# A change to a kernel

A Trainium2 kernel in raw Bass. Each change is traced through the code before it is run; then its result is given, and at the end why.

## The inputs

From the reference program:

~~~python
kernel_name = 'mk_adaln_attn_ffn_d2_seqx_r4_6bc801'
~~~

The reference program's inputs, by name, type and shape:

~~~text
x: float32 [2, 1024, 256]
itok_B_0_6: int32 [2]
itok_B_0_7: int32 [2]
itok_Sx32_0_1023: int32 [1024, 32]
condB_uprev: float32 [2]
itok_B_0_8: int32 [2]
mask_SxS_bk0: bool [1024, 1024]
mask_Sx32_bk1: bool [1024, 32]
L0_cond_down_w: float32 [8, 256, 128]
L0_cond_down_b: float32 [8, 128]
L0_cond_up_w: float32 [8, 128, 256]
L0_cond_up_b: float32 [8, 256]
L0_cond_ln_g: float32 [8, 256]
L0_cond_ln_b: float32 [8, 256]
L0_attn_key: float32 [4, 256, 256]
L0_attn_value: float32 [4, 256, 256]
L0_attn_time_maa_x: float32 [256]
L0_attn_time_maa_w: float32 [256]
L0_attn_time_maa_k: float32 [256]
L0_attn_time_maa_v: float32 [256]
L0_attn_time_maa_r: float32 [256]
L0_attn_time_maa_w1: float32 [256, 128]
L0_attn_time_maa_w2: float32 [4, 32, 256]
L0_attn_time_decay: float32 [256]
L0_attn_time_decay_w1: float32 [256, 64]
L0_attn_time_decay_w2: float32 [64, 256]
L0_attn_time_faaaa: float32 [4, 64]
L0_attn_W_r: float32 [256, 256]
L0_attn_W_k: float32 [256, 256]
L0_attn_W_v: float32 [256, 256]
L0_attn_W_o: float32 [256, 256]
L0_attn_ln_w: float32 [256]
L0_attn_ln_b: float32 [256]
L0_cond2_W1: float32 [256, 1024]
L0_cond2_b1: float32 [1024]
L0_cond2_W2: float32 [1024, 192]
L0_cond2_b2: float32 [192]
L0_cond2_We: float32 [8, 1024, 64]
L0_cond2_be: float32 [8, 64]
L0_ffn_Wg: float32 [256, 8]
L0_ffn_W1: float32 [8, 256, 1024]
L0_ffn_b1: float32 [8, 1024]
L0_ffn_W2: float32 [8, 1024, 256]
L0_ffn_b2: float32 [8, 256]
L1_cond_Wq: float32 [256, 256]
L1_cond_bq: float32 [256]
L1_cond_Wk: float32 [256, 256]
L1_cond_bk: float32 [256]
L1_cond_Wv: float32 [256, 256]
L1_cond_bv: float32 [256]
L1_cond_Wo: float32 [256, 256]
L1_cond_bo: float32 [256]
L1_attn_Wq: float32 [256, 16, 64]
L1_attn_Wk: float32 [256, 16, 64]
L1_attn_Wv: float32 [256, 16, 64]
L1_attn_Wo: float32 [16, 64, 256]
L1_cond2_W1: float32 [10, 256, 64]
L1_cond2_b1: float32 [10, 64]
L1_cond2_W2: float32 [10, 64, 256]
L1_cond2_b2: float32 [10, 256]
L1_cond2_gamma: float32 [10, 256]
L1_cond2_beta: float32 [10, 256]
L1_ffn_W_r: float32 [256, 256]
L1_ffn_W_k: float32 [256, 256]
L1_ffn_W_v: float32 [256, 256]
L1_ffn_mu_r: float32 [256]
L1_ffn_mu_k: float32 [256]
~~~

## The kernel

This version passes the check below. Parts that the changes do not touch are left out, as marked.

~~~python
from contextlib import ExitStack
import numpy as np
import concourse.bass as bass
from concourse import mybir
F32 = mybir.dt.float32
BF16 = mybir.dt.bfloat16
I32 = mybir.dt.int32
U32 = mybir.dt.uint32
U8 = mybir.dt.uint8
ALU = mybir.AluOpType
ACT = mybir.ActivationFunctionType
AX = mybir.AxisListType
P = 128
B = 2
S = 1024
D = 256
N = B * S
NT = N // P
TB_ = S // P
E = 8
FH = 1024
CAP = 512
ENG = ("pe", "act", "dve", "pool", "sp")
class Prog:
    def __init__(self, nc, ctx):
        self.nc, self.ctx = nc, ctx
        self.q = {e: [] for e in ENG}
        self.n = {}
        self.seen = {e: {} for e in ENG}
        self.sem = {}
        self.k = 0
        self.bar = []
        self.phase("p0")
    def new_sem(self, name):
        self.k += 1
        s = self.ctx.enter_context(self.nc.semaphore(f"{name}_{self.k}"))
        self.n[s] = 0
        return s
    def phase(self, name):
        for e in ("pe", "act", "dve", "pool"):
            self.sem[e] = self.new_sem(f"{name}_{e}")
    def wait(self, e, *hs):
        for h in hs:
            if h is None:
                continue
            if isinstance(h, list):
                self.wait(e, *h)
                continue
            s, v = h
            if self.seen[e].get(s, 0) < v:
                self.seen[e][s] = v
                self.q[e].append(lambda eng, s=s, v=v: eng.wait_ge(s, v))
    def op(self, e, fn, *waits, inc=True):
        self.wait(e, *waits)
        if not inc:
            self.q[e].append(lambda eng: fn(eng))
            return None
        s = self.sem[e]
        self.n[s] += 1
        self.q[e].append(lambda eng, s=s: fn(eng).then_inc(s, 1))
        return (s, self.n[s])
    def dma(self, e, sem, fn, *waits):
        self.wait(e, *waits)
        self.n[sem] += 16
        self.q[e].append(lambda eng, s=sem: fn(eng).then_inc(s, 16))
        return (sem, self.n[sem])
    def barrier(self, name):
        last = [(self.sem[e], self.n[self.sem[e]]) for e in ("pe", "act", "dve", "pool")]
        last = [h for h in last if h[1]]
        self.bar = last
        for e in ("pe", "act", "dve", "pool"):
            self.wait(e, *last)
        self.phase(name)
        return last
class Arena:
    def __init__(self, t, size):
        self.t, self.size, self.lo, self.hi = t, size, 0, size
    def up(self, n, dt=F32):
        a, self.lo = self.lo, self.lo + n
        assert self.lo <= self.hi, (self.lo, self.hi)
        v = self.t[:, a:a + n]
        return v if dt == F32 else v.bitcast(dt)
    def down(self, n):
        self.hi -= n
        assert self.lo <= self.hi, (self.lo, self.hi)
        return self.t[:, self.hi:self.hi + n]
CV = ["maa_x", "maa_w", "maa_k", "maa_v", "maa_r", "decay", "faaaa", "ln_w", "ln_b", "bq", "bk", "mu_r", "mu_k", "bo"]
CIDX = {n: 2 * i for i, n in enumerate(CV)}
CB1 = 2 * len(CV)
NCV = CB1 + 8 + 64
def build(nc, a, out, dbg=None):
    with ExitStack() as ctx:
        pr = Prog(nc, ctx)
        op, dma = pr.op, pr.dma
        WORDS = 52600
        arena = Arena(ctx.enter_context(nc.sbuf_tensor("arena", [P, WORDS], F32)), WORDS)
        PS = ctx.enter_context(nc.psum_tensor("PS", [P, 8, 512], F32))
        bank_free = [[] for _ in range(8)]
        bank_at = [0]
        def bank():
            i = bank_at[0]
            bank_at[0] = (i + 1) % 8
            return i, bank_free[i]
        def mm(out_, lhsT, rhs, start, stop, waits=(), inc=None):
            return op("pe", lambda e: e.matmul(out_, lhsT, rhs, start=start, stop=stop), *waits,
                      inc=stop if inc is None else inc)
        ident = arena.up(P)
# ... lines 108 to 111 left out
        X = arena.up(NT * D).rearrange("p (t c) -> p t c", t=NT)
# ... lines 113 to 117 left out
        def cv(name, c):
            i = CIDX[name] + c
            return cvec[:, i:i + 1]
# ... lines 121 to 127 left out
        def load_id(i, n):
            def f(e):
                regs[i] = e.value_load(ids[0:1, i:i + 1], min_val=0, max_val=n - 1)
            pr.wait("sp", h_ids)
            pr.q["sp"].append(f)
        def load(sem, dst, src, *waits):
            return dma("sp", sem, lambda e: e.dma_start(dst, src), *waits)
        def load_by(sem, dst, src_of, i, *waits):
            return dma("sp", sem, lambda e: e.dma_start(dst, src_of(regs[i])), *waits)
        def kmaj(name, c=2):
            return a[name].rearrange("(c p) n -> p c n", c=c)
        base0 = arena.lo
        Xg = nc.dram_tensor("xg", (2 * E * CAP, D), F32, kind="Internal").ap()
        Ye = nc.dram_tensor("ye", (E * CAP, D), F32, kind="Internal").ap()
        s_x = pr.new_sem("s_x")
        def adapter(tag, bi, K, n_ids, idx0, down, down_b, up, up_b, gb, srcT, dstT, waits, wb):
            sem = pr.new_sem("s_ad")
            wd, wu, small, bub, zT, xb, y, st = wb
            load_id(idx0 + bi, n_ids)
            load_by(sem, wd, lambda r: a[down].rearrange("e (c p) k -> e p c k", c=2)[bass.ds(r, 1)].rearrange("e p c k -> (e p) c k"), idx0 + bi, *waits)
            load_by(sem, wu[0:K], lambda r: a[up][bass.ds(r, 1)].rearrange("e k h -> (e k) h"), idx0 + bi)
            load_by(sem, small, lambda r: a[gb][bass.ds(r, 1)].rearrange("e p c -> (e p) c"), idx0 + bi)
            h_w = load_by(sem, bub, lambda r: a[up_b][bass.ds(r, 1)].rearrange("e h -> (e h)").partition_broadcast(P), idx0 + bi)
            xs = X[:, TB_ * bi:TB_ * bi + TB_, :]
            h_xb = op("pool", lambda e: e.tensor_tensor(xb, xs, bub.unsqueeze(1).broadcast_to([P, TB_, D]), ALU.add), h_w, *waits)
            hz = []
            yield
            for n in range(2):
                i, fr = bank()
                for c in range(2):
                    h = mm(PS[0:K, i, :], wd[:, c, :], srcT[:, c, 512 * n:512 * n + 512], c == 0, c == 1, [h_w, fr, waits])
                h = op("act", lambda e, i=i, n=n: e.activation(zT[0:K, 512 * n:512 * n + 512], PS[0:K, i, :], ACT.Relu, bias=small[0:K, 4:5]), h)
                bank_free[i] = [h]
# ... lines 161 to 195 left out
        def in_turns(gens):
            out_ = [None] * len(gens)
            live = list(range(len(gens)))
            while live:
                for g in list(live):
                    v = next(gens[g], "end")
                    if v == "end":
                        live.remove(g)
                    else:
                        out_[g] = v
            return out_
        def adapter_space(K):
            return (arena.up(2 * K).rearrange("p (c k) -> p c k", c=2), arena.up(D), arena.up(8)[:, 0:5], arena.up(D),
                    arena.up(S), arena.up(TB_ * D).rearrange("p (t c) -> p t c", t=TB_),
                    arena.up(TB_ * D).rearrange("p (t c) -> p t c", t=TB_), arena.up(96))
        def to_T(src, dst, waits, eng="act"):
            last = []
            for g in range(2):
                for c in range(2):
                    i, fr = bank()
                    for j in range(4):
                        t = 4 * g + j
                        h = op("pe", lambda e, i=i, j=j, t=t, c=c: e.transpose(PS[:, i, P * j:P * j + P], src[:, t, P * c:P * c + P], ident), fr, waits, inc=(j == 3))
                    if eng == "act":
                        h = op("act", lambda e, i=i, c=c, g=g: e.copy(dst[:, c, 512 * g:512 * g + 512], PS[:, i, :]), h)
# ... lines 221 to 225 left out
        def finish():
            last = [(pr.sem[e], pr.n[pr.sem[e]]) for e in ("pe", "act", "dve", "pool") if pr.n[pr.sem[e]]] or pr.bar
            s_o = pr.new_sem("s_o")
            for b in range(B):
                h = dma("sp", s_o, lambda e, b=b: e.dma_start(out.rearrange("(t p) c -> p t c", p=P)[:, TB_ * b:TB_ * b + TB_, :], X[:, TB_ * b:TB_ * b + TB_, :]), last)
            pr.wait("sp", h)
            with nc.Block() as block:
                for name, eng in (("sync", "sp"), ("tensor", "pe"), ("scalar", "act"), ("vector", "dve"), ("gpsimd", "pool")):
                    def run(e, items=pr.q[eng]):
                        for it in items:
                            it(e)
                    {"sync": block.sync, "tensor": block.tensor, "scalar": block.scalar, "vector": block.vector, "gpsimd": block.gpsimd}[name](run)
# ... lines 238 to 264 left out
        for b in range(B):
            load_id(2 + b, E)
            load(s_wc, Wc[b][:, :, 0:192], a["L0_cond2_W2"].rearrange("(f p) n -> p f n", f=8))
            load_by(s_wc, Wc[b][:, :, 192:256], lambda r: a["L0_cond2_We"].rearrange("e (f p) n -> e p f n", f=8)[bass.ds(r, 1)].rearrange("e p f n -> (e p) f n"), 2 + b)
            load(s_wc, bc[b][:, 0:192], a["L0_cond2_b2"].partition_broadcast(P))
            load_by(s_wc, bc[b][:, 192:256], lambda r: a["L0_cond2_be"][bass.ds(r, 1)].rearrange("e n -> (e n)").partition_broadcast(P), 2 + b)
        h_wc = load(s_wc, Wg, kmaj("L0_ffn_Wg"))
        pr.barrier("b")
        arena.lo = mark2
        def full():
            return arena.up(2 * S).rearrange("p (c s) -> p c s", c=2)
# ... lines 276 to 284 left out
        KR, RR = full(), full()
        rp = full()
        Wb = arena.up(P)
        PB = arena.up(P)
        TD = arena.up(16).rearrange("p (c n) -> p c n", c=2)
        KD = [arena.up(S) for _ in range(2)]
        ATb = arena.up(14 * P)
        def flat(z):
            return z.rearrange("p c s -> p (c s)")
        RP2 = [flat(z).rearrange("p (n a h l) -> p n a h l", n=8, a=8, h=2) for z in (kT, wT)]
        AS = flat(tmp)[:, 0:14 * P].rearrange("p (q m k) -> p q m k", q=7, m=2)
        TT = [z.rearrange("p (q m n h l) -> p q m n h l", q=7, m=2, n=4, h=2) for z in (ATb, flat(rT)[:, 0:14 * P])]
        SD = [flat(xx)[:, S * j:S * j + S].rearrange("p (n j) -> p n j", n=8) for j in range(2)]
# ... lines 298 to 303 left out
        for b in range(B):
# ... lines 305 to 322 left out
            for q, (f, nm) in enumerate(((0, "w"), (1, "k"), (2, "v"), (3, "r"))):
# ... lines 324 to 357 left out
                dT = {"k": kT, "v": vT, "r": rT}[nm]
                hh = []
                for c in range(2):
                    for n in range(2):
# ... lines 362 to 366 left out
                        bank_free[i] = [h]
                        hh.append(h)
                if nm == "v":
                    for t in range(0, TB_, 2):
# ... lines 371 to 375 left out
                        bank_free[i] = [h]
                        hh.append(h)
                rd[q % 2] = [hh]
                ek[nm] = hh
            hk, hv, hr = ek["k"], ek["v"], ek["r"]
            w4, r4, k4, v4 = (z.rearrange("p c (m l) -> p (c m) l", l=16) for z in (wT, rT, kT, vT))
# ... lines 382 to 400 left out
            rp5 = rp.rearrange("p c (n a l) -> p c n a l", n=8, a=8)
            def spread(c, eng, waits):
                h = op(eng, lambda e: e.memset(RP2[c], 0.0), waits)
                hs_ = []
                for hh_ in range(2):
                    rows = slice(64 * hh_, 64 * hh_ + 64)
                    hs_.append(op("act", lambda e, rows=rows, hh_=hh_: e.copy(RP2[c][rows, :, :, hh_, :], rp5[rows, c]), h, hrp))
                return hs_
            G4, y4 = (z.rearrange("p c (m l) -> p (c m) l", l=16) for z in (Gb, yl))
            rg4 = [z.rearrange("p c (m l) -> p (c m) l", l=16) for z in (rg, kT)]
# ... lines 411 to 414 left out
            for dl in range(17):
                L = 16 - dl
                if dl < 16:
                    dst = rg4[dl % 2]
                    if dl:
                        hrg = [op(eng, lambda e, ms=ms, dl=dl, L=L, dst=dst: e.tensor_tensor(dst[:, ms, 0:L], r4[:, ms, dl:16], G4[:, ms, 0:L], ALU.mult), hG, rg_rd[dl % 2])
                               for eng, ms in (("pool", slice(96, 128)), ("dve", slice(0, 96)))]
                        if dl < 15:
                            hG = op("dve", lambda e, dl=dl, L=L: e.tensor_tensor(G4[:, :, 0:L - 1], G4[:, :, 0:L - 1], w4[:, :, dl:15], ALU.mult), hrg, hw)
# ... lines 424 to 456 left out
            def rounds(c):
# ... lines 458 to 460 left out
                def turn(q0):
# ... lines 462 to 464 left out
                    for q in range(q0, q0 + nq):
                        for m in range(2):
                            o = 256 * (q - q0) + P * m
                            h = op("pe", lambda e, q=q, m=m, o=o: e.transpose(PS[:, i, o:o + P], AS[:, q - 1, m, :], ident), fr, ha[q], inc=(q == q0 + nq - 1 and m == 1))
                    as_new.append(h)
                    o = TT[c][:, q0 - 1:q0 - 1 + nq].rearrange("p q m n h l -> p (q m n h l)")
# ... lines 471 to 505 left out
            def states(c):
                i, fr = bank()
                for n in range(8):
                    for hh_ in range(2):
                        ch = P * c + 64 * hh_
                        h = mm(PS[64 * hh_:64 * hh_ + 64, i, 64 * n:64 * n + 64], KEs[c][:, P * n + 64 * hh_:P * n + 64 * hh_ + 64], vtok[:, n, ch:ch + 64], True, True, [fr, hKE[c], hv], inc=(n == 7 and hh_ == 1))
                hs = op("dve", lambda e: e.memset(St[:, c, 0, :], 0.0), hprev)
                for n in range(7):
# ... lines 514 to 519 left out
            def outputs(c):
                for g in range(2):
                    i, fr = bank()
                    for j in range(4):
# ... lines 524 to 526 left out
                        for hh_ in range(2):
                            r_, ch = 64 * hh_, P * c + 64 * hh_
                            h = mm(PS[r_:r_ + 64, i, o + 16:o + P].rearrange("p (q l) -> p q l", l=16), vtok[:, n, ch:ch + 64], TT[c][:, :, n // 4, n % 4, hh_, :], False, True, inc=(j == 3 and hh_ == 1))
                    ys = yl[:, c, 512 * g:512 * g + 512]
                    h = op("dve", lambda e, i=i, ys=ys: e.tensor_tensor(ys, ys, PS[:, i, :], ALU.add), h, hyl)
# ... lines 532 to 549 left out
            for g in range(32):
                h = op("dve", lambda e, g=g: e.bn_aggr(mv[:, g, :], st[:, 6 * g:6 * g + 6]), h if g == 0 else None)
            h = op("dve", lambda e: e.tensor_scalar(st[:, 256:288], mv[:, :, 1], 0.00064, None, ALU.add), h)
            h = op("act", lambda e: e.activation(st[:, 288:320], st[:, 256:288], ACT.Sqrt), h)
            h = op("dve", lambda e: e.reciprocal(st[:, 320:352], st[:, 288:320]), h)
            h = op("dve", lambda e: e.tensor_tensor(yg, yg, mv[:, :, 0:1].broadcast_to([P, 32, 64]), ALU.subtract), h)
            h = op("dve", lambda e: e.tensor_tensor(yg, yg, st[:, 320:352].unsqueeze(2).broadcast_to([P, 32, 64]), ALU.mult), h)
            hyn = h
            hT_n = []
            for c in range(2):
                for g in range(2):
                    i, fr = bank()
                    for j in range(4):
                        t = 4 * g + j
                        h = op("pe", lambda e, i=i, j=j, t=t, c=c: e.transpose(PS[:, i, P * j:P * j + P], ytok[:, t, P * c:P * c + P], ident), fr, hyn, inc=(j == 3))
                    h = op("act", lambda e, i=i, c=c, g=g: e.activation(tmp[:, c, 512 * g:512 * g + 512], PS[:, i, :], ACT.Identity, bias=cv("ln_b", c), scale=cv("ln_w", c)), h, as_rd)
                    bank_free[i] = [h]
                    hT_n.append(h)
            for t in range(0, TB_, 2):
                i, fr = bank()
                for j in range(2):
                    for k in range(2):
                        h = mm(PS[:, i, D * j:D * j + D], tmp[:, k, P * (t + j):P * (t + j) + P], Wo[:, k, :], k == 0, k == 1, [fr, hT_n])
                xs = X[:, TB_ * b + t:TB_ * b + t + 2, :]
                h = op("dve", lambda e, i=i, xs=xs: e.tensor_tensor(xs, xs, PS[:, i, :].rearrange("p (a c) -> p a c", a=2), ALU.add), h)
                bank_free[i] = [h]
            hprev = [(pr.sem[e], pr.n[pr.sem[e]]) for e in ("pe", "act", "dve", "pool")]
        bar = pr.barrier("c")
        if dbg == "x0":
            return finish()
        arena.lo = base0
        CN = arena.up(4 * S).bitcast(BF16).rearrange("p (t k) -> p t k", t=TB_)
        PM = arena.up(2 * S).bitcast(U8).rearrange("p (t k) -> p t k", t=TB_)
        e_mark = arena.lo
        C1 = arena.up(NT * D).rearrange("p (t c) -> p t c", t=NT)
        c_mark = arena.lo
        b2e = arena.up(E * D)
        s_b2 = pr.new_sem("s_b2")
        h_wc = [h_wc, load(s_b2, b2e, a["L0_ffn_b2"].rearrange("e c -> (e c)").partition_broadcast(P), bar)]
        NEX = 2
        exw = [(arena.up(2 * FH).rearrange("p (c n) -> p c n", c=2), arena.up(8 * D).rearrange("p (f n) -> p f n", f=8)) for _ in range(NEX)]
        h_ex = {}
        s_ex = [pr.new_sem("s_ex") for _ in range(NEX)]
        def get_w(e_, waits=()):
            load(s_ex[e_ % NEX], exw[e_ % NEX][0], a["L0_ffn_W1"][e_].rearrange("(c p) n -> p c n", c=2), *waits)
            h_ex[e_] = load(s_ex[e_ % NEX], exw[e_ % NEX][1], a["L0_ffn_W2"][e_].rearrange("(f p) n -> p f n", f=8))
        for e_ in range(NEX):
            get_w(e_, [bar])
        zt = arena.up(2048)
        iota = arena.up(S)
        pki = arena.up(TB_ * 32).bitcast(I32).rearrange("p (t j) -> p t j", t=TB_)
        pkf = arena.up(TB_ * 32).rearrange("p (t j) -> p t j", t=TB_)
        pkm = arena.up(TB_ * 8).bitcast(U8).rearrange("p (t j) -> p t j", t=TB_)
        hit = arena.up(S // 2).bitcast(BF16)
        pkmf = arena.up(TB_ * 32).rearrange("p (t j) -> p t j", t=TB_)
        s_pk = pr.new_sem("s_pk")
        load(s_pk, iota, a["k_iota"])
        load(s_pk, pki, a["idx"].rearrange("(t p) j -> p t j", p=P))
        load(s_pk, pkm, a["imask"].rearrange("(t p) j -> p t j", p=P))
        h_pk = load(s_pk, PM, a["pmask"].rearrange("(t p) k -> p t k", p=P))
        h = op("pool", lambda e: e.tensor_copy(pkf, pki), h_pk)
        h = op("pool", lambda e: e.tensor_scalar(pkf, pkf, 1.0, None, ALU.add), h)
        h2 = op("pool", lambda e: e.tensor_copy(pkmf, pkm), h_pk)
        h = op("pool", lambda e: e.tensor_tensor(pkf, pkf, pkmf, ALU.mult), h, h2)
        h = op("pool", lambda e: e.tensor_scalar(pkf, pkf, 1.0, None, ALU.subtract), h)
        h_pkf = h
        def count(eng, t, j, h):
            col = pkf[:, t, j:j + 1]
            if j == 0:
                return op(eng, lambda e: e.tensor_scalar(CN[:, t, :], iota, col, None, ALU.is_equal), h_pkf)
            if eng == "dve":
                return op(eng, lambda e: e.scalar_tensor_tensor(out=CN[:, t, :], in0=iota, scalar=col, in1=CN[:, t, :], op0=ALU.is_equal, op1=ALU.add), h)
            h = op(eng, lambda e: e.tensor_scalar(hit, iota, col, None, ALU.is_equal), h)
            return op(eng, lambda e: e.tensor_tensor(CN[:, t, :], CN[:, t, :], hit, ALU.add), h)
        cn_h = [None] * TB_
        cn_work = {"pool": [(t, j) for t in range(2) for j in range(32)] + [(7, j) for j in range(10)],
                   "dve": [(t, j) for t in range(2, 8) for j in range(10 if t == 7 else 0, 32)]}
        LB = nc.dram_tensor("prior", (S, S), F32, kind="Internal").ap()
        lbw, lbt = zt[:, 0:S], zt[:, S:2 * S]
        s_lb = pr.new_sem("s_lb")
        h_lb = [None] * TB_
        lb_at = []
        def prior(t):
            while later:
                later.pop()()
            busy = h_lb[lb_at[-1]] if lb_at else h_zero
            lb_at.append(t)
            h = op("dve", lambda e: e.tensor_scalar(lbw, CN[:, t, :], 1.0, None, ALU.max), cn_h[t], busy)
            h = op("act", lambda e: e.activation(lbw, lbw, ACT.Ln), h)
            h2 = op("dve", lambda e: e.tensor_scalar(lbt, CN[:, t, :], 0.0, 1e30, ALU.is_equal, ALU.mult), busy)
            later.append(lambda: h_lb.__setitem__(t, load(s_lb, LB[P * t:P * t + P, :], lbt, op("dve", lambda e: e.tensor_tensor(lbt, lbt, lbw, ALU.subtract), h, h2))))
        later = []
        def pump(eng, n):
            for _ in range(min(n, len(cn_work[eng]))):
                t, j = cn_work[eng].pop(0)
                cn_h[t] = count(eng, t, j, cn_h[t])
                if eng == "dve" and j in (4, 14):
                    while later:
                        later.pop()()
                if eng == "dve" and j == 31:
                    prior(t)
        pump("pool", 18)
        h = op("dve", lambda e: e.memset(zt, 0.0))
        s_z = pr.new_sem("s_z")
        for j in range(4):
            h_zero = dma("act", s_z, lambda e, j=j: e.dma_start(Xg[1024 * j:1024 * j + 1024, :].rearrange("(p r) c -> p (r c)", p=P), zt), h)
        xT1 = [arena.up(2 * S).rearrange("p (c s) -> p c s", c=2) for _ in range(B)]
        hb = [arena.up(8 * 512).rearrange("p (f s) -> p f s", f=8) for _ in range(2)]
        hb_rd = [[], []]
        xT_h = [to_T(X[:, TB_ * b:TB_ * b + TB_, :], xT1[b], [], "dve") for b in range(B)]
        def mlp_hidden(src, s0, w, bias, func, dst, waits):
            last = None
            for f in range(8):
                i, fr = bank()
                for k in range(2):
                    h = mm(PS[:, i, :], w[:, k, P * f:P * f + P], src[:, k, s0:s0 + 512], k == 0, k == 1, [fr, waits])
                last = op("act", lambda e, i=i, f=f: e.activation(dst[:, f, :], PS[:, i, :], func, bias=cvec[:, bias + f:bias + f + 1]), h)
                bank_free[i] = [last]
            return last
        def mlp_out(src, w, bias, dst, waits, dwaits):
            hs_ = []
            for t in range(0, 4, 2):
                i, fr = bank()
                for j in range(2):
                    for f in range(8):
                        h = mm(PS[:, i, D * j:D * j + D], src[:, f, P * (t + j):P * (t + j) + P], w[:, f, :], f == 0, f == 7, [fr, waits])
                h2 = op("dve", lambda e, i=i, t=t: e.tensor_tensor(dst[:, t:t + 2, :], PS[:, i, :].rearrange("p (a c) -> p a c", a=2), bias.unsqueeze(1).broadcast_to([P, 2, D]), ALU.add), h, dwaits)
                bank_free[i] = [h2]
                hs_.append(h2)
            return h, hs_
        pend = None
        hC = []
        for q in range(5):
            pump("dve", 7)
            if q < 4:
                b, n = q // 2, q % 2
                hh = mlp_hidden(xT1[b], 512 * n, W1c, CB1, ACT.Gelu, hb[q % 2], [h_wc, xT_h[b], hb_rd[q % 2]])
            if pend is not None:
                pq, ph = pend
                hp, hs_ = mlp_out(hb[pq % 2], Wc[pq // 2], bc[pq // 2], C1[:, 4 * pq:4 * pq + 4, :], [ph], [h_wc])
                hb_rd[pq % 2] = [hp]
                hC += hs_
            pend = (q, hh) if q < 4 else None
        xr0, xr1 = (z.rearrange("p c s -> p (c s)") for z in xT1)
        hT_ = [to_T(C1[:, TB_ * b:TB_ * b + TB_, :], xT1[b], [hC], "dve") for b in range(B)]
        rt = arena.up(1600)
        at = [0]
        def ra(n):
            at[0] += n
            return rt[:, at[0] - n:at[0]]
        def v8(z):
            return z.rearrange("p (t e) -> p t e", e=8)
        PR, M8, OH, PQ = ra(128), ra(128), ra(256), ra(256)
        IX = ra(128).bitcast(U32)
        IXF = ra(32).rearrange("p (k t) -> p k t", k=2)
        BS = ra(256)
        s1, s2, wk, posk, keep, sl, tk = (ra(32).rearrange("p (k t) -> p k t", k=2) for _ in range(7))
        cnt = ra(8)
        WK = ra(32).rearrange("p (k t) -> p k t", k=2)
        SI = ra(32).bitcast(I32).rearrange("p (k t) -> p k t", k=2)
        GI = ra(32).bitcast(I32).rearrange("p (k t) -> p k t", k=2)
        i, fr = bank()
        for t in range(NT):
            for k in range(2):
                h = mm(PS[:, i, 8 * t:8 * t + 8], xT1[t // 8][:, k, P * (t % 8):P * (t % 8) + P], Wg[:, k, :], k == 0, k == 1, [fr, hT_, h_wc], inc=(t == NT - 1 and k == 1))
        LG = v8(PS[:, i, 0:128])
        def dv(fn, *w):
            return op("dve", fn, *w)
# ... lines 718 to 731 left out
        h = dv(lambda e: e.tensor_copy(IXF, v8(IX)[:, :, 0:2].rearrange("p t k -> p k t")), h3)
        iota8 = kslot[:, 0:8]
        OHv = OH.rearrange("p (k t e) -> p k t e", k=2, t=16)
        for k in range(2):
            hoh = dv(lambda e, k=k: e.tensor_tensor(OHv[:, k], iota8.unsqueeze(1).broadcast_to([P, 16, 8]), IXF[:, k, :].unsqueeze(2).broadcast_to([P, 16, 8]), ALU.is_equal), h, h_wc)
        h = dv(lambda e: e.tensor_tensor(s1[:, 0, :], M8k[:, 0, :], M8k[:, 1, :], ALU.add), h2)
        h = dv(lambda e: e.tensor_scalar(s1[:, 0, :], s1[:, 0, :], 1e-9, None, ALU.add), h)
        h = dv(lambda e: e.reciprocal(s2[:, 0, :], s1[:, 0, :]), h)
        hwk = dv(lambda e: e.tensor_tensor(wk, M8k, s2[:, 0:1, :].broadcast_to([P, 2, 16]), ALU.mult), h)
        i, fr = bank()
        h = mm(PS[:, i, 0:256], triu, OH, True, True, [fr, hoh])
        h = mm(PS[:, i, 256:512], onesm, OH, True, True)
        BSv = BS.rearrange("p (k t e) -> p k t e", k=2, t=16)
        TOT = PS[:, i, 256:512].rearrange("p (k t e) -> p k t e", k=2, t=16)
        PQv = PQ.rearrange("p (k t e) -> p k t e", k=2, t=16)
        h0_ = dv(lambda e: e.memset(BSv[:, :, 0, :], -1.0), h)
        for t in range(1, NT):
            h0_ = dv(lambda e, t=t: e.tensor_tensor(BSv[:, :, t, :], BSv[:, :, t - 1, :], TOT[:, :, t - 1, :], ALU.add), h0_)
        h1 = dv(lambda e: e.tensor_tensor(cnt, BSv[:, 0, 15, :], TOT[:, 0, 15, :], ALU.add), h0_)
        h1 = dv(lambda e: e.tensor_scalar(cnt, cnt, 1.0, float(CAP), ALU.add, ALU.min), h1)
        h2 = dv(lambda e, i=i: e.tensor_tensor(PQ, PS[:, i, 0:256], BS, ALU.add), h0_)
        bank_free[i] = [h2]
        h2 = dv(lambda e: e.tensor_tensor(PQv[:, 1], PQv[:, 1], cnt.unsqueeze(1).broadcast_to([P, 16, 8]), ALU.add), h2, h1)
        h2 = dv(lambda e: e.tensor_tensor(PQ, PQ, OH, ALU.mult), h2)
        h2 = dv(lambda e: e.tensor_reduce(posk, PQv, AX.X, ALU.add), h2)
        h3 = dv(lambda e: e.tensor_scalar(keep, posk, float(CAP), None, ALU.is_lt), h2)
        h4 = dv(lambda e: e.scalar_tensor_tensor(out=sl, in0=IXF, scalar=float(CAP), in1=posk, op0=ALU.mult, op1=ALU.add), h2)
        hWK = dv(lambda e: e.tensor_tensor(WK, wk, keep, ALU.mult), hwk, h3)
        h5 = dv(lambda e: e.tensor_tensor(sl, sl, keep, ALU.mult), h3, h4)
        hGI = dv(lambda e: e.tensor_copy(GI, sl), h5)
        trash = kslot[:, 8:24]
        h6 = dv(lambda e: e.tensor_scalar(tk, keep, -1.0, 1.0, ALU.mult, ALU.add), h3)
        for k in range(2):
            h7 = dv(lambda e, k=k: e.tensor_scalar(s1[:, k, :], trash, float(N * k), None, ALU.add), h)
        h7 = dv(lambda e: e.tensor_tensor(tk, tk, s1, ALU.mult), h6, h7)
        h7 = dv(lambda e: e.tensor_tensor(sl, sl, tk, ALU.add), h7, hGI)
        hSI = dv(lambda e: e.tensor_copy(SI, sl), h7)
        s_sc = pr.new_sem("s_sc")
        for k in range(2):
            for t in range(NT):
                h_sc = dma("pool", s_sc, lambda e, k=k, t=t: e.indirect_dma_start(
                    Xg[:, :], bass.IndirectOffsetOnAxis(ap=SI[:, k, t:t + 1].bitcast(U32), axis=0), C1[:, t, :], None), hSI, hC, h_zero)
        pump("pool", 56)
        xg = [arena.up(4 * D).rearrange("p (t c) -> p t c", t=4) for _ in range(2)]
        xgT = [xr0[:, 1024 * j:1024 * j + 1024].rearrange("p (c s) -> p c s", c=2) for j in range(2)]
        ye = [xr1[:, 1024 * j:1024 * j + 1024].rearrange("p (t c) -> p t c", t=4) for j in range(2)]
        xg_rd, xgT_rd, ye_rd = [[]] * 3, [[]] * 2, [[]] * 2
        s_xg = [pr.new_sem("s_xg") for _ in range(2)]
        s_ye = [pr.new_sem("s_ye") for _ in range(2)]
        hb_rd = [[(pr.sem["pe"], pr.n[pr.sem["pe"]])]] * 2
        h_yst = []
        h_xg = {}
        def get_x(e_):
            h_xg[e_] = load(s_xg[e_ % 2], xg[e_ % 2], Xg[CAP * e_:CAP * e_ + CAP, :].rearrange("(t p) c -> p t c", p=P), h_sc, xg_rd[e_ % 2])
        for e_ in range(2):
            get_x(e_)
        pend = None
        for e_ in range(E + 1):
            pump("dve", 10 if e_ < E else 0)
            if e_ in (E - 2, E):
                while later:
                    later.pop()()
                prior(e_ // E)
            if e_ == E:
                later.pop()()
            if e_ < E:
                u = e_ % 2
                T_ = []
                for c in range(2):
                    i, fr = bank()
                    for j in range(4):
                        h = op("pe", lambda e, i=i, j=j, c=c, u=u: e.transpose(PS[:, i, P * j:P * j + P], xg[u][:, j, P * c:P * c + P], ident), fr, h_xg[e_], inc=(j == 3))
                    h2 = op("act", lambda e, i=i, c=c, e_=e_: e.copy(xgT[e_ % 2][:, c, :], PS[:, i, :]), h, xgT_rd[e_ % 2])
                    bank_free[i] = [h2]
                    T_.append(h2)
                xg_rd[u] = [h]
                if e_ + 2 < E:
                    get_x(e_ + 2)
                w1e, w2e = exw[e_ % NEX]
                hh = mlp_hidden(xgT[e_ % 2], 0, w1e, CB1 + 8 + 8 * e_, ACT.Gelu_apprx_tanh, hb[e_ % 2], [h_ex[e_], T_, hb_rd[e_ % 2]])
                xgT_rd[e_ % 2] = [(pr.sem["pe"], pr.n[pr.sem["pe"]])]
                pump("dve", 9)
            if pend is not None:
                pe_, ph = pend
                hp, hs_ = mlp_out(hb[pe_ % 2], exw[pe_ % NEX][1], b2e[:, D * pe_:D * pe_ + D], ye[pe_ % 2], [ph], [h_wc, ye_rd[pe_ % 2]])
                hb_rd[pe_ % 2] = [hp]
                h = load(s_ye[pe_ % 2], Ye[CAP * pe_:CAP * pe_ + CAP, :].rearrange("(t p) c -> p t c", p=P), ye[pe_ % 2], hs_)
                ye_rd[pe_ % 2] = [h]
                h_yst.append(h)
                if pe_ + NEX < E:
                    get_w(pe_ + NEX, [hp])
            pend = (e_, hh) if e_ < E else None
        done_x = [(pr.sem[e], pr.n[pr.sem[e]]) for e in ("pe", "act", "dve", "pool")] + [h_sc, h_yst]
        gt = [zt[:, D * j:D * j + D] for j in range(8)]
        s_g = [pr.new_sem("s_g") for _ in range(8)]
        gt_rd = [[] for _ in range(8)]
        hx_ = [None] * NT
        def combine(t):
            for k in range(2):
                u = (2 * t + k) % 8
                h = dma("pool", s_g[u], lambda e, k=k, t=t, u=u: e.indirect_dma_start(
                    gt[u], None, Ye[:, :], bass.IndirectOffsetOnAxis(ap=GI[:, k, t:t + 1].bitcast(U32), axis=0)), h_yst, gt_rd[u], hGI, h_lb)
                h = dv(lambda e, k=k, t=t, u=u: e.scalar_tensor_tensor(out=X[:, t, :], in0=gt[u], scalar=WK[:, k, t:t + 1], in1=X[:, t, :], op0=ALU.mult, op1=ALU.add), h, hx_[t], hWK)
                hx_[t] = h
                gt_rd[u] = [h]
        for t in range(TB_):
            combine(t)
        x_rdy = [[hx_[TB_ - 1]], None]
        def phase_e(ebar, x_rdy):
            arena.lo = e_mark
            arena.hi = hi0
            FP = [nc.dram_tensor(f"parts{k}", (3, D, S), BF16, kind="Internal").ap() for k in range(4)]
            Wall = arena.up(8 * D)
            Wq4, Wk4, Wv4, Wo4 = (Wall[:, 2 * D * j:2 * D * j + 2 * D].rearrange("p (c n) -> p c n", c=2) for j in range(4))
            bvb = arena.up(D)
            xT4 = arena.up(2 * S).rearrange("p (c s) -> p c s", c=2)
            LOb = arena.up(S)
            K6 = arena.up(8 * S).bitcast(BF16).rearrange("p (h s) -> p h s", h=16)
            Q6 = [arena.up(8 * P).bitcast(BF16).rearrange("p (h s) -> p h s", h=16) for _ in range(2)]
            V4 = [arena.up(TB_ * 272).rearrange("p (t h j) -> p t h j", t=TB_, h=16) for _ in range(2)]
            X4T = [arena.down(2 * S).rearrange("p (c s) -> p c s", c=2) for _ in range(2)]
            Oc = arena.up(2 * S).rearrange("p (t c) -> p t c", t=TB_)
            Ab = [arena.up(S) for _ in range(2)]
            Sb = [arena.up(S) for _ in range(3)]
            Pt = [arena.up(S) for _ in range(8)]
            Tb = arena.up(S)
            OT = arena.up(512)
            mr = arena.up(8)
            rc = arena.up(16)
            ub = arena.up(8)
            s_e = pr.new_sem("s_e")
            for w_, n_ in ((Wq4, "Wq"), (Wk4, "Wk"), (Wv4, "Wv"), (Wo4, "Wo")):
                load(s_e, w_, kmaj("L1_cond_" + n_), ebar)
            h_we = load(s_e, bvb, a["L1_cond_bv"].partition_broadcast(P))
            QF = X4T[0]
            HM = X4T[1].rearrange("p c s -> p (c s)").bitcast(BF16).rearrange("p (k c s) -> p k c s", k=2, c=2)
            LO = LOb.bitcast(BF16).rearrange("p (c s) -> p c s", c=2)
            s_fp = [pr.new_sem("s_fp") for _ in range(4)]
            s_k6 = [pr.new_sem("s_k6") for _ in range(4)]
            s_q6 = [pr.new_sem("s_q6") for _ in range(2)]
            h_fp, h_k6, h_v4 = {}, {}, {}
            stg = []
            xt_rd = []
            SBK, PBK, OBK = [(0, 1), (2, 3)], [4, 5, 6], 7
            p_at = [0]
            p_fr = [list(bank_free[i]) for i in PBK]
            def pbank():
                u = p_at[0] % 3
                p_at[0] += 1
                return PBK[u], u
            def get_k(b, g4):
                for g, part in enumerate((0, 1, 0, 2, 0, 1)):
                    h_k6[b, g4] = dma("sp", s_k6[g4], lambda e, g=g, part=part: e.dma_start(
                        K6[16 * g:16 * g + 16, 4 * g4:4 * g4 + 4, :], FP[2 * b + 1][part].rearrange("(h r) s -> r h s", r=16)[:, 4 * g4:4 * g4 + 4, :]), h_fp[2 * b + 1], k_fr[g4])
            def prep(b):
# ... lines 887 to 898 left out
                for kq in (1, 0):
                    w_, bias_, sc = ((Wq4, "bq", -0.25), (Wk4, "bk", 1.0))[kq]
                    hq = []
                    for c in range(2):
                        for n in range(2):
# ... lines 904 to 910 left out
                            yield
                    hh = []
                    for c in range(2):
                        h = op("act", lambda e, c=c: e.copy(HM[:, 0, c], QF[:, c]), hq, stg)
                        h = dv(lambda e, c=c: e.tensor_tensor(QF[:, c], QF[:, c], HM[:, 0, c], ALU.subtract), h)
                        yield
                        h = op("act", lambda e, c=c: e.copy(HM[:, 1, c], QF[:, c]), h)
                        hh.append(dv(lambda e, c=c: e.tensor_tensor(LO[:, c], QF[:, c], HM[:, 1, c], ALU.subtract), h, stg))
                        yield
                    j = 2 * b + kq
                    for part, src in ((0, HM[:, 0]), (1, HM[:, 1]), (2, LO)):
                        hd = dma("sp", s_fp[j], lambda e, j=j, part=part, src=src: e.dma_start(FP[j][part].rearrange("(c p) s -> p c s", p=P), src), hh)
                    h_fp[j] = hd
                    stg = [hd]
                    if kq and b == 0:
                        for g4 in range(4):
                            get_k(0, g4)
# ... lines 928 to 942 left out
            if dbg == "x1":
                return
            s_u = pr.new_sem("s_u")
            h_u = load(s_u, ub[:, 0:B], a["u"].rearrange("o b -> (o b)").partition_broadcast(P), pr.bar)
            h = op("act", lambda e: e.activation(ub[:, 2:4], ub[:, 0:2], ACT.Exp, scale=-5.0), h_u)
            h = op("pool", lambda e: e.tensor_scalar(ub[:, 2:4], ub[:, 2:4], 10.0, None, ALU.mult), h)
# ... lines 949 to 952 left out
            SP_, LD_ = ub[:, 4:6], ub[:, 6:8]
            h_one = [op("pool", lambda e, v=v: e.memset(v[:, :, :, 16:17], 1.0)) for v in V4]
            s_fr = [[], []]
            h_oz = dv(lambda e: e.memset(PS[:, OBK, :], 0.0), pr.bar)
            sb_fr, pt_fr, ab_fr = [[], [], []], [[] for _ in range(8)], [[], []]
            q_fr = [[], []]
            h_q6, h_ab = {}, {}
            s_ab = [pr.new_sem("s_ab") for _ in range(2)]
            def get_q(m):
                b, t = m // TB_, m % TB_
                for g, part in enumerate((0, 0, 1, 0, 2, 1)):
                    h_q6[m] = dma("sp", s_q6[m % 2], lambda e, g=g, part=part, b=b, t=t, m=m: e.dma_start(
                        Q6[m % 2][16 * g:16 * g + 16], FP[2 * b][part].rearrange("(h r) s -> r h s", r=16)[:, :, P * t:P * t + P]), q_fr[m % 2], h_fp[2 * b])
            def bias(m, part):
                b, t = m // TB_, m % TB_
                A, T = Ab[m % 2], Tb
                if part == 0:
                    h_ab[m] = load(s_ab[m % 2], A, LB[P * t:P * t + P, :], ab_fr[m % 2], h_lb, pr.bar)
                    return
                hh, h2 = h_ab[m], h_ab.get(m - 1)
                hh = op("pool", lambda e: e.tensor_scalar(A, A, SP_[:, b:b + 1], 1.0, ALU.mult, ALU.mult), hh, h_u)
                h2 = op("pool", lambda e: e.tensor_scalar(T, PM[:, t, :], -1.0, 1.0, ALU.mult, ALU.add), h2, h_u)
                h2 = op("pool", lambda e: e.tensor_scalar(T, T, LD_[:, b:b + 1], 1.0, ALU.mult, ALU.mult), h2)
                h_ab[m] = op("pool", lambda e: e.tensor_tensor(A, A, T, ALU.add), hh, h2)
            Tb1 = X4T[1]
            Tb2 = K6.rearrange("p h s -> p (h s)").bitcast(F32)[:, 0:2 * S].rearrange("p (c s) -> p c s", c=2)
# ... lines 979 to 987 left out
            def scores(z):
# ... lines 989 to 991 left out
                for n in range(2):
                    h = mm(PS[:, bk[n], :], Q6[m % 2][0:96, h_, :], K6[0:96, h_, 512 * n:512 * n + 512], True, True, [s_fr[z % 2], h_q6[m], h_k6[b, h_ // 4]], inc=(n == 1))
                if h_ % 4 == 3 and m == TB_ - 1:
                    k_fr[h_ // 4] = [h]
                    get_k(1, h_ // 4)
# ... lines 997 to 1007 left out
            def expo(z):
                sbt, acc = Sb[z % 3], mr[:, z % 4:z % 4 + 1]
                h = op("act", lambda e: e.activation(sbt, sbt, ACT.Exp, bias=acc, scale=-1.0), st_[z])
                mr_rd[z] = h
                st_[z] = h
            def turn(z):
                sbt, ptt = Sb[z % 3], Pt[z % 8]
                hs_ = []
                for g in range(2):
                    i, u = pbank()
                    for j in range(4):
                        k = 4 * g + j
                        h = op("pe", lambda e, i=i, j=j, k=k: e.transpose(PS[:, i, P * j:P * j + P], sbt[:, P * k:P * k + P], ident), p_fr[u], st_[z], inc=(j == 3))
                    eng = "dve" if g == 0 else "act"
                    if eng == "dve":
                        h2 = dv(lambda e, i=i: e.tensor_copy(ptt[:, 0:512], PS[:, i, :]), h, pt_fr[z % 8])
                    else:
                        h2 = op("act", lambda e, i=i, g=g: e.copy(ptt[:, 512 * g:512 * g + 512], PS[:, i, :]), h, pt_fr[z % 8])
                    p_fr[u] = [h2]
                    hs_.append(h2)
                sb_fr[z % 3] = [h]
                st_[z] = hs_
            def values(z, ks):
                nonlocal o_fr, ot_rd
# ... lines 1032 to 1034 left out
                for k in ks:
                    for d in range(4):
                        r = 32 * d
                        h = mm(PS[r:r + 17, OBK, P * g:P * g + P], V4[b][:, k, h_ + d, :], Pt[(z + d) % 8][:, P * k:P * k + P], k == 0, k == 7, [[st_[z + x] for x in range(4)], o_fr, h_v4[b], h_one], inc=(k == 7 and d == 3))
                if ks[-1] < 7:
                    return
# ... lines 1041 to 1045 left out
            def gather(m):
                nonlocal ot_rd
                i, u = pbank()
                for j in range(4):
                    h = op("pe", lambda e, j=j: e.transpose(PS[:, i, P * j:P * j + P], OT[:, P * j:P * j + P], ident), p_fr[u], ot_h[-4:], inc=(j == 3))
                ot_rd = [h]
                p_fr[u] = None
                return i, u, h
            def normal(m, i, u, h):
                ov = PS[:, i, :].rearrange("p (h j) -> p h j", h=16)
                h = dv(lambda e: e.reciprocal(rc, ov[:, :, 16]), h)
                h = dv(lambda e: e.tensor_tensor(Oc[:, m % TB_, :].rearrange("p (h j) -> p h j", h=16), ov[:, :, 0:16], rc.unsqueeze(2).broadcast_to([P, 16, 16]), ALU.mult), h, oc_fr)
                p_fr[u] = [h]
                return h
            def closing(b, h):
                nonlocal oc_fr
                Ot = (Tb2 if b else Tb1)
                hs_ = []
                for g in range(2):
                    for c in range(2):
# ... lines 1066 to 1071 left out
                        p_fr[u] = [h3]
                        hs_.append(h3)
                        yield
                for c in range(2):
                    for n in range(2):
                        i, u = pbank()
                        for k in range(2):
                            h2 = mm(PS[:, i, :], Wo4[:, k, P * c:P * c + P], Ot[:, k, 512 * n:512 * n + 512], k == 0, k == 1, [p_fr[u], hs_])
                        h3 = op("act", lambda e, i=i, c=c, n=n: e.activation(X4T[b][:, c, 512 * n:512 * n + 512], PS[:, i, :], ACT.Identity, bias=cv("bo", c)), h2)
                        p_fr[u] = [h3]
# ... lines 1082 to 1089 left out
            NZ = len(items)
            for z in range(NZ + 12):
                if z >= 20 and z % 2:
                    next(extra, None)
                if z < NZ:
                    if items[z][1] in (3, 7) and items[z][0] + 1 < B * TB_:
                        bias(items[z][0] + 1, items[z][1] // 4)
                    scores(z)
                if 2 <= z < NZ + 2:
                    turn(z - 2)
                if z < NZ:
                    expo(z)
                if z >= 5 and (z - 5) // 4 < NZ // 4 and (z - 5) % 4:
                    values((z - 5) // 4 * 4, ((0, 1, 2), (3, 4, 5), (6, 7))[(z - 5) % 4 - 1])
                if z >= 23 and (z - 23) % 16 == 0:
                    m = (z - 23) // 16
                    h = normal(m, *gather(m))
# ... lines 1107 to 1120 left out
        for _ in attend:
# ... lines 1122 to 1126 left out
        if dbg == "c2":
            hh = []
            for b in range(B):
                for t in range(TB_):
# ... lines 1131 to 1136 left out
        def phase_f():
            arena.lo = base0
            fbar = pr.bar
            Wq5, Wk5, Wv5 = (arena.up(2 * FH).rearrange("p (c n) -> p c n", c=2) for _ in range(3))
            Wo5 = arena.up(8 * D).rearrange("p (f n) -> p f n", f=8)
# ... lines 1142 to 1198 left out
            def geom(t):
                k0 = max(t - 1, 0)
                k1 = min(t + 2, 8)
                return k0, k1, P * (k1 - k0)
# ... lines 1203 to 1231 left out
            def scale(z):
                u, t = steps[z]
                w = geom(t)[2] + 64
                g = 2 * (z % 4)
                h = dv(lambda e: e.reciprocal(sm[:, g:g + 2], sm[:, g:g + 2]), state["e", z])
                hd = []
                for d in range(2):
                    pbt = Pb[(2 * z + d) % 6]
                    hd.append(op("pool", lambda e, pbt=pbt, d=d: e.tensor_scalar(pbt[:, 0:w], pbt[:, 0:w], sm[:, g + d:g + d + 1], 1.0, ALU.mult, ALU.mult), h))
                state["d", z] = hd
# ... lines 1242 to 1281 left out
            def project(b, t, i=7):
                for k in range(8):
                    h = mm(PS[:, i, 0:D], yT[b][:, k, P * t:P * t + P], Wo5[:, k, :], k == 0, k == 7, [bfree[i], y_at[b]])
                xs = X[:, TB_ * b + t, :]
                h = dv(lambda e: e.tensor_tensor(xs, xs, PS[:, i, 0:D], ALU.add), h)
                bfree[i] = [h]
            for c in range(8):
                chunk(0, c, c)
            NZ = len(steps)
# ... lines 1291 to 1309 left out
        def phase_g():
# ... lines 1311 to 1322 left out
            R = arena.up(TB_ * D).rearrange("p (t c) -> p t c", t=TB_)
# ... lines 1324 to 1365 left out
def layouts(i):
# ... lines 1367 to 1375 left out
    def col(v):
        return v.reshape(-1, P).T
# ... lines 1378 to 1383 left out
    def gb(g, b, bd):
        e = g.shape[0]
        pad = np.zeros((e, P, 1), np.float32)
        pad[:, :bd.shape[1], 0] = bd
        return np.concatenate([g.reshape(e, 2, P).transpose(0, 2, 1), b.reshape(e, 2, P).transpose(0, 2, 1), pad], axis=2)
# ... lines 1389 to 1407 left out
    NEG = np.float32(-1e9)
# ... lines 1409 to 1416 left out
def kernel(**inputs):
    import concourse.bacc as _bacc
    from concourse.bass_utils import run_bass_kernel_spmd as _run
    nc = _bacc.Bacc("TRN2", target_bir_lowering=False, num_devices=1)
    arrays, aps = {}, {}
    for name, v in layouts(inputs).items():
        arrays[f"in_{name}"] = v
        aps[name] = nc.dram_tensor(f"in_{name}", v.shape, mybir.dt.from_np(v.dtype), kind="ExternalInput").ap()
    out = nc.dram_tensor("out_0", (N, D), F32, kind="ExternalOutput").ap()
    build(nc, aps, out)
    r = _run(nc, [arrays], core_ids=[0])
    return r.results[0]["out_0"].reshape(B, S, D)
~~~

## The check

Each version is built for the chip and then run in the instruction-level simulator with its race detector on. The run must end, and the outputs must be finite and agree with the reference within bounds. A version can fail by a data race, a semaphore race, a deadlock, NaN or inf, wrong values, a read of memory that it has not written, or a refusal by the build. The simulator fills memory that was never written with NaN and refuses most reads of bytes that still belong to an earlier tile.

## Change 1, to the kernel above

~~~diff
--- before.py
+++ after.py
@@ -589,12 +589,13 @@
         NEX = 2
         exw = [(arena.up(2 * FH).rearrange("p (c n) -> p c n", c=2), arena.up(8 * D).rearrange("p (f n) -> p f n", f=8)) for _ in range(NEX)]
         h_ex = {}
-        s_ex = [pr.new_sem("s_ex") for _ in range(NEX)]
-        def get_w(e_, waits=()):
-            load(s_ex[e_ % NEX], exw[e_ % NEX][0], a["L0_ffn_W1"][e_].rearrange("(c p) n -> p c n", c=2), *waits)
-            h_ex[e_] = load(s_ex[e_ % NEX], exw[e_ % NEX][1], a["L0_ffn_W2"][e_].rearrange("(f p) n -> p f n", f=8))
+        s_ex = [[pr.new_sem("s_ex") for _ in range(NEX)] for _ in range(2)]
+        def get_w(e_, layer, waits=()):
+            src = (a["L0_ffn_W1"][e_].rearrange("(c p) n -> p c n", c=2), a["L0_ffn_W2"][e_].rearrange("(f p) n -> p f n", f=8))[layer]
+            h_ex[e_, layer] = load(s_ex[layer][e_ % NEX], exw[e_ % NEX][layer], src, *waits)
         for e_ in range(NEX):
-            get_w(e_, [bar])
+            get_w(e_, 0, [bar])
+            get_w(e_, 1)
         zt = arena.up(2048)
         iota = arena.up(S)
         pki = arena.up(TB_ * 32).bitcast(I32).rearrange("p (t j) -> p t j", t=TB_)
@@ -622,8 +623,8 @@
             h = op(eng, lambda e: e.tensor_scalar(hit, iota, col, None, ALU.is_equal), h)
             return op(eng, lambda e: e.tensor_tensor(CN[:, t, :], CN[:, t, :], hit, ALU.add), h)
         cn_h = [None] * TB_
-        cn_work = {"pool": [(t, j) for t in range(2) for j in range(32)] + [(7, j) for j in range(10)],
-                   "dve": [(t, j) for t in range(2, 8) for j in range(10 if t == 7 else 0, 32)]}
+        cn_work = {"pool": [(t, j) for t in range(2) for j in range(32)] + [(7, j) for j in range(4)],
+                   "dve": [(t, j) for t in range(2, 8) for j in range(4 if t == 7 else 0, 32)]}
         LB = nc.dram_tensor("prior", (S, S), F32, kind="Internal").ap()
         lbw, lbt = zt[:, 0:S], zt[:, S:2 * S]
         s_lb = pr.new_sem("s_lb")
@@ -643,7 +644,7 @@
             for _ in range(min(n, len(cn_work[eng]))):
                 t, j = cn_work[eng].pop(0)
                 cn_h[t] = count(eng, t, j, cn_h[t])
-                if eng == "dve" and j in (4, 14):
+                if eng == "dve" and j == 8:
                     while later:
                         later.pop()()
                 if eng == "dve" and j == 31:
@@ -771,7 +772,7 @@
             for t in range(NT):
                 h_sc = dma("pool", s_sc, lambda e, k=k, t=t: e.indirect_dma_start(
                     Xg[:, :], bass.IndirectOffsetOnAxis(ap=SI[:, k, t:t + 1].bitcast(U32), axis=0), C1[:, t, :], None), hSI, hC, h_zero)
-        pump("pool", 56)
+        pump("pool", 50)
         xg = [arena.up(4 * D).rearrange("p (t c) -> p t c", t=4) for _ in range(2)]
         xgT = [xr0[:, 1024 * j:1024 * j + 1024].rearrange("p (c s) -> p c s", c=2) for j in range(2)]
         ye = [xr1[:, 1024 * j:1024 * j + 1024].rearrange("p (t c) -> p t c", t=4) for j in range(2)]
@@ -808,18 +809,20 @@
                 if e_ + 2 < E:
                     get_x(e_ + 2)
                 w1e, w2e = exw[e_ % NEX]
-                hh = mlp_hidden(xgT[e_ % 2], 0, w1e, CB1 + 8 + 8 * e_, ACT.Gelu_apprx_tanh, hb[e_ % 2], [h_ex[e_], T_, hb_rd[e_ % 2]])
+                hh = mlp_hidden(xgT[e_ % 2], 0, w1e, CB1 + 8 + 8 * e_, ACT.Gelu_apprx_tanh, hb[e_ % 2], [h_ex[e_, 0], T_, hb_rd[e_ % 2]])
                 xgT_rd[e_ % 2] = [(pr.sem["pe"], pr.n[pr.sem["pe"]])]
+                if e_ + NEX < E:
+                    get_w(e_ + NEX, 0, xgT_rd[e_ % 2])
                 pump("dve", 9)
             if pend is not None:
                 pe_, ph = pend
-                hp, hs_ = mlp_out(hb[pe_ % 2], exw[pe_ % NEX][1], b2e[:, D * pe_:D * pe_ + D], ye[pe_ % 2], [ph], [h_wc, ye_rd[pe_ % 2]])
+                hp, hs_ = mlp_out(hb[pe_ % 2], exw[pe_ % NEX][1], b2e[:, D * pe_:D * pe_ + D], ye[pe_ % 2], [ph, h_ex[pe_, 1]], [h_wc, ye_rd[pe_ % 2]])
                 hb_rd[pe_ % 2] = [hp]
                 h = load(s_ye[pe_ % 2], Ye[CAP * pe_:CAP * pe_ + CAP, :].rearrange("(t p) c -> p t c", p=P), ye[pe_ % 2], hs_)
                 ye_rd[pe_ % 2] = [h]
                 h_yst.append(h)
                 if pe_ + NEX < E:
-                    get_w(pe_ + NEX, [hp])
+                    get_w(pe_ + NEX, 1, [hp])
             pend = (e_, hh) if e_ < E else None
         done_x = [(pr.sem[e], pr.n[pr.sem[e]]) for e in ("pe", "act", "dve", "pool")] + [h_sc, h_yst]
         gt = [zt[:, D * j:D * j + D] for j in range(8)]
~~~

### Trace

1. The hunks, in order.
- Hunk 1: `s_ex` becomes two lists of NEX = 2 semaphores, indexed by layer and then by slot. `get_w(e_, layer, waits)` loads one of W1 and W2 into `exw[e_ % NEX][layer]`. The start-up loop issues W1 with `[bar]` and W2 with no waits.
- Hunk 2: `cn_work` gives pool tile 7 with j = 0..3 (was 0..9), and dve tile 7 with j = 4..31 (was 10..31).
- Hunk 3: the deferred flush in `pump` happens at j == 8 (was 4 and 14). It touches `lbt`, `lbw`, `LB` and `s_lb`.
- Hunk 4: `pump("pool", 56)` becomes 50.
- Hunk 5: the hidden layer waits `h_ex[e_, 0]`. The W1 reload follows it, waiting `xgT_rd`. `mlp_out` waits `h_ex[pe_, 1]`, and the W2 reload waits `hp`.

2. Initial weight loads. Is W2's start-up load ordered after phase b, having no waits? `get_w(e_, 0, [bar])` precedes it on sp, and `wait` puts the barrier waits into that queue. The sequencer takes its instructions in order, so the W2 DMA is issued after those waits. `*waits` on `[bar]` passes a list, which `wait` unfolds. The order is closed by the in-queue barrier waits.

3. W1 slot reuse. At e_ = 0, `mlp_hidden` reads `exw[0][0]` on PE. Afterwards `xgT_rd[0] = [(pr.sem["pe"], pr.n[pr.sem["pe"]])]` holds the count of the last incrementing matmul, which is f = 7, k = 1. Matmuls complete in program order by the Trainium skill's TensorE page, so this count covers all 16 reads. `get_w(2, 0, xgT_rd[0])` passes one (sem, value) tuple, a legal form. e_ = 3 is the same with slot 1. At e_ = 5 expert 7 is loaded; at e_ = 6 the test 8 < 8 stops it. No other reader of W1 is printed.

4. W2 slot reuse. `mlp_out` for pe_ = 0 runs in iteration 1 and reads `exw[0][1]` after waiting for `h_ex[0, 1]`. `get_w(2, 1, [hp])` waits for its last matmul. That load is issued in iteration 1, and its consumer, pe_ = 2, comes in iteration 3. The key `(2, 1)` exists by then. Keys `(0,0), (0,1), (1,0), (1,1)` come from the start-up loop.

5. Semaphores. Could two DMAs in flight share one count? `s_ex[0][0]` reaches 16 for expert 0 and 32 for expert 2. Expert 2's DMA waits for PE work that itself waited for 16. `s_ex[1][0]` behaves likewise through `hp`. So each semaphore has one DMA in flight, which is stricter than the earlier sharing of W1 and W2. Two more semaphores are used; the total cannot be formed from the printed lines.

6. Deadlock. The new sp wait on PE's hidden layer stands before the `Ye` store of pe_ = e_-1. Does hidden(e_) need something later on sp? It needs `h_xg[e_]` and `h_ex[e_, 0]`, issued two iterations earlier, and banks and `hb` freed by earlier-traced instructions. Every wait names a handle that already exists when it is traced, so the queues contain no cycle.

7. Pool share. The list has 64 + 4 = 68 items. The calls are `pump("pool", 18)` and `pump("pool", 50)`, giving 68. Tile 7 with j = 3 is traced before the expert loop. The dve item (7, 4) receives that handle through `cn_h[7]`, so the accumulation in `CN[:, 7, :]` is ordered across engines.

8. Dve share. The list has tiles 2..6, which is 5 × 32 = 160, plus j = 4..31 of tile 7, which is 28. The sum is 188. The printed calls are `pump("dve", 7)` in `for q in range(5)`, which is 35; `pump("dve", 10 if e_ < E else 0)`, which is 8 × 10 = 80; and `pump("dve", 9)` inside `if e_ < E`, which is 8 × 9 = 72. The sum is 187. Before the change the list had 160 + 22 = 182, so 187 sufficed with 5 to spare. The move adds 6.

9. The last trips by hand. After e_ = 6 the dve total is 35 + 7 × 19 = 168, so items up to (7, 11) are done. At e_ = 7 the first pump reaches 178, ending at (7, 21). The second takes nine more, (7, 22) to (7, 30). Iteration 8 pumps 0. Item (7, 31) stays in the list. The unprinted routing lines 718 to 731 sit before the expert loop; a dve pump there would supply the missing item, but none is printed.

10. What depends on (7, 31)? `if eng == "dve" and j == 31: prior(t)` is the only route to `prior(7)`. The explicit calls are `prior(e_ // E)` for e_ = 6 and 8, which give tiles 0 and 1. So `prior(7)` is not called, `h_lb[7]` remains None, and `LB[896:1024, :]` receives no store. `wait` skips None silently, and `later.pop()()` at e_ = 8 finds the closure of `prior(1)`, so tracing raises no error.

11. The consumer. `bias(m, 0)` loads `LB[P * t:P * t + P, :]` into `Ab[m % 2]`. For t = 7, reached at m = 7 and m = 15, it reads rows 896..1023 of an Internal DRAM tensor that only `prior` stores. Those bytes are unwritten and hold the NaN fill, and the pool `tensor_scalar` consumes them next.

12. Flush at j == 8. For t = 3, the closure from `prior(2)` is popped after (3, 8). For t = 7, dve starts at 4 and passes 8, so the closure from `prior(6)` is popped there. `prior` also flushes before taking `busy`, so `lbw` and `lbt` are not overwritten before their store is known. At e_ = 6, after 159 items, the flush and `prior(0)` come first; item (6, 31) then calls `prior(6)`, which flushes it. No overlap arises.

13. Weighing. The weight split closes on the PE counts and separate semaphores. The dve list is one item longer than the printed pumps take, on every schedule. That leaves the last prior tile unstored and later read. NaN in the output would be the consequence of that read. The reservation is an unseen pump in lines 718 to 731. The forecast is a failure by a read of never-written DRAM in `LB`.

Verdict before the run: it reads memory that it has not written, or goes out of bounds (chance of passing: 22 in 100).

### Result

The version produced NaN or inf.

~~~text
NonfiniteError: prior has 131072 nan elements, 100%
~~~

## Trying a fix

Steps 8 to 11 found it: the printed dve pumps take 187 of 188 items, so (7, 31) stays in the list and `prior(7)` never runs. The message's 131072 NaNs in `prior` are 128 × 1024, exactly the unstored rows `LB[896:1024, :]`.

~~~diff
--- before.py
+++ after.py
@@ -789,5 +789,5 @@
         pend = None
         for e_ in range(E + 1):
-            pump("dve", 10 if e_ < E else 0)
+            pump("dve", 10 if e_ < E else 1)
             if e_ in (E - 2, E):
                 while later:
~~~

The ninth trip takes item (7, 31), making 188, and calls `prior(7)`. The flush at e_ == E stores that tile before `prior(1)` takes `lbt`, and the last pop stores tile 1. All entries of `h_lb` then exist before `combine`. Earlier trips keep their order, and no space or semaphore is added. The remaining risk is a second fault in the split weight loads that the NaN hid; their waits appear complete. Chance of passing: 93 in 100.

The patched version passed the check.

The pass confirms that one more dve item was missing and that no second fault was hidden behind the NaN; the split weight loads ran in it, though no run tested that hunk alone, and the patched version was not run on a chip. The patch cures the fault and keeps every part of the change. It leaves no slack: 188 taken for 188 items. `prior(7)` now runs in the last trip, so `prior(1)` waits for its store. No other printed place needs mending.

## Why change 1 failed

The rule that decides the case is arithmetic in the code: a list drained by fixed pump counts must be no longer than their sum. The passing kernel was protected by its split, 160 + 22 = 182 dve items against the same 187. A chip would be harmed too (not run): nothing would store the block, so `bias` would load whatever those HBM bytes held before.

The trace in hindsight. The forecast was right about the failure and its cause; the run reports it as NaN, where the verdict named a read of unwritten memory. Steps 8 to 10 decided it, and their counts agree when recounted, as does the 159 of step 12: 35 + 6 × 19 + 10.

The message shows the unwritten read as NaN in `prior` itself, before any output named in step 13. Steps 9 and 13 kept a doubt about a pump in the left-out routing lines; the missing block settles that none there supplied the item. The patched version keeps the lines of the weight-load steps 2 to 6 and passes.

To carry over. When work is moved between queues that are drained by fixed pump counts, add up the new list against every pump call, and look at what the last item triggers, here the only call that stores the last tile of `LB`.
